# A change to a kernel

A Trainium2 kernel in raw Bass. Each change is traced through the code before it is run; then its result is given, and at the end why.

## The inputs

From the reference program:

~~~python
kernel_name = 'mk_adj_resnorm_d4_adj_256_762a5c'
~~~

The reference program's inputs, by name, type and shape:

~~~text
x: float32 [2708, 256]
adj: float32 [2708, 2708]
L0_gnn_gat_W: float32 [3, 256, 256]
L0_gnn_gat_a: float32 [3, 512, 1]
L0_gnn_edge_Wih: float32 [768, 256]
L0_gnn_edge_Whh: float32 [768, 256]
L0_gnn_edge_bih: float32 [768]
L0_gnn_edge_bhh: float32 [768]
L0_gnn_node_Wih: float32 [768, 256]
L0_gnn_node_Whh: float32 [768, 256]
L0_gnn_node_bih: float32 [768]
L0_gnn_node_bhh: float32 [768]
L1_gnn_W: float32 [256, 256]
L1_gnn_b: float32 [256]
L2_gnn_W: float32 [2, 256, 128]
L2_gnn_a: float32 [2, 256, 1]
L3_gnn_W: float32 [256, 256]
L3_gnn_a_src: float32 [4, 64]
L3_gnn_a_dst: float32 [4, 64]
L3_gnn_bias: float32 [256]
~~~

## The kernel

This version passes the check below. Parts that the changes do not touch are left out, as marked.

~~~python
from contextlib import ExitStack, contextmanager
import numpy as np
import concourse.bass as bass
from concourse import mybir
F32 = mybir.dt.float32
BF16 = mybir.dt.bfloat16
I32 = mybir.dt.int32
U8 = mybir.dt.uint8
ALU = mybir.AluOpType
ACT = mybir.ActivationFunctionType
AX_X = mybir.AxisListType.X
RMAX = bass.bass_isa.ReduceOp.max
P = 128
# ... lines 14 to 18 left out
T = -(-N // R)
TAIL = N - (T - 1) * R
RPC = 4
W = RPC * R
CW2 = RPC * R2
SIZES = (4, 4, 4, 3, 3, 4)
WIDE = 3
CH = len(SIZES)
FIRST_TILE = [sum(SIZES[:c]) for c in range(CH + 1)]
assert FIRST_TILE[CH] == T
QUADS = T // 4
LOADS = (QUADS + 1) // 2
H0, H2, H3 = 3, 2, 4
# ... lines 32 to 60 left out
        before = self.count
# ... lines 62 to 68 left out
def wid(c):
    return min(N, FIRST_TILE[c + 1] * R) - col(c)
def col(c):
    return FIRST_TILE[c] * R
def chunk_of(t):
    return max(c for c in range(CH) if FIRST_TILE[c] <= t)
def slot_of(t):
    return t - FIRST_TILE[chunk_of(t)]
def rows_in(c):
    return [kp(t) for t in range(FIRST_TILE[c], FIRST_TILE[c + 1])]
def blocks2(c):
    rows = min(CW2, N - c * CW2)
    return [min(R2, rows - r) for r in range(0, rows, R2)]
def rows_done(c):
    return min(N, CW2 * (c + 1))
def whole_after(c):
    return [t for t in range(T) if all((2 * r + 1) % N < rows_done(c) and (2 * r) % N < rows_done(c)
                                       for r in (t * R, min(N, t * R + R) - 1))
            and (2 * (t * R) // N == (2 * (min(N, t * R + R) - 1) + 1) // N or rows_done(c) == N)]
BATCH = [[t for t in whole_after(c) if c == 0 or t not in whole_after(c - 1)] for c in range(CH)]
ORDER = sum(BATCH, [])
assert sorted(ORDER) == list(range(T))
assert all(sum(len(b) for b in BATCH[:c + 1]) <= sum(len(blocks2(i)) for i in range(c + 1)) for c in range(CH))
def batch_end(b):
    return sum(len(i) for i in BATCH[:b + 1])
def wide(c):
    return min(WW, N - c * WW)
def before(m):
    return m // (T - 1) * T + m % (T - 1)
def strips_landed(n):
    return sum(16 * (H0 if j % T == T - 1 else 1) for j in range(n % 4, n + 1, 4))
def tiles_in(c):
    return len(rows_in(c))
class WideLoad:
    def __init__(self, i):
        self.i, self.buf = i, i % WIDE
        self.c, self.k = divmod(i, LOADS * 2)
        self.tiles = range(4 * self.k, min(4 * self.k + 4, T))
# ... lines 107 to 115 stand in the diff
    V, S, G, PE = nc.vector, nc.scalar, nc.gpsimd, nc.tensor
    e_rows = nc.dram_tensor("e_rows", (H0, T * R), F32).ap()
    d_rows = nc.dram_tensor("d_rows", (H0, T * R), F32).ap()
    m_rows = nc.dram_tensor("m_rows", (CH, H0 * W), F32).ap()
    r2_rows = nc.dram_tensor("r2_rows", (H2, T * R), F32).ap()
    r3_rows = nc.dram_tensor("r3_rows", (H3, T * R), F32).ap()
    adj_T = nc.dram_tensor("adj_T", (N, N), F32).ap()
    hw_rows = nc.dram_tensor("hw_rows", (N, H0 * D), F32).ap()
    heads2 = nc.dram_tensor("heads2", (H2 * N, C2), F32).ap()
    with ExitStack() as ctx:
        ARENA = 53208
        arena = ctx.enter_context(nc.sbuf_tensor("arena", [P, ARENA], F32))
        psum = ctx.enter_context(nc.psum_tensor("banks", [P, 8, 512], F32))
        top = [0]
        def sb(*shape, dt=F32):
            n = int(np.prod(shape))
            words = n if dt == F32 else (n + 1) // 2 if dt == BF16 else (n + 3) // 4
            a = arena[:, top[0]:top[0] + words]
            top[0] += words + words % 2
            assert top[0] <= ARENA, top[0]
            if dt != F32:
                a = a.bitcast(dt)[:, 0:n]
            if len(shape) > 1:
                names = "abcd"[:len(shape)]
                a = a.rearrange(f"p ({' '.join(names)}) -> p {' '.join(names)}", **dict(zip(names, shape)))
            return a
        def sem(name):
            return ctx.enter_context(nc.semaphore(name))
        ident = sb(P)
        ones = sb(P)
        zrow = sb(BANK, dt=BF16)
        xnat = sb(T, D)
        dn = sb(T)
        rowsum = sb(T)
# ... lines 150 to 170 left out
        has_neg = sb(1)
        has_neg_int = has_neg.bitcast(I32)
# ... lines 173 to 212 left out
        m_bc = sb(2, H0, W)
# ... lines 214 to 282 left out
        def bank(i, n=1):
            return psum[:, i:i + n, :].rearrange("p b n -> p (b n)")
# ... lines 285 to 298 left out
        steps = dict(A="transposed diag_ok at_ok mask_ok e21_free summed", C="relu_ok clamp_ok y_ok p_ok")
# ... lines 300 to 308 left out
        l2_scaled, l2_p, l2_mm, l2_read, l2_heads = (sem(f"l2_{s}") for s in ("scaled", "p", "mm", "read", "heads"))
# ... lines 310 to 312 left out
        den_log, nst_ok, nst_ps, nst_sb, m_out = (sem(s) for s in ("den_log", "nst_ok", "nst_ps", "nst_sb", "m_out"))
# ... lines 314 to 319 left out
        g_tps, g_tok, g_ready, g_pre, g_thok, g_tok2, g_nok = (
# ... lines 321 to 370 left out
        def head_of(n, h):
            c, t = divmod(n, T)
            if t < T - 1:
                return (E[0:R, n % 3, h, 0:wid(c)], m_bc[0:R, c % 2, h, 0:wid(c)], e_neg[0:R, h, t:t + 1], e6[0:R, h, t:t + 1])
            part = slice(h * GAP, (h + 1) * GAP)
            return E[part, n % 3, 0, 0:wid(c)], m_bc[part, c % 2, h, 0:wid(c)], e_tail[part, 1:2], e_tail[part, 0:1]
# ... lines 377 to 381 left out
        def shifts_there(eng, c):
            if c:
                eng.wait_ge(mbc_in, 16 * c)
            else:
                eng.wait_ge(nst_sb, H0)
        def h1_bank(t):
            return 4 + t % 4 if t < FIRST_TILE[CH - 1] else (1, 3, 5)[(t - FIRST_TILE[CH - 1]) % 3]
# ... lines 389 to 403 left out
        def empty(c, last, acc, width, dst):
            if not last:
                return V.tensor_copy(dst[:, FIRST_TILE[c]:FIRST_TILE[c + 1], :], acc[:, 0:tiles_in(c) * width].rearrange(
                    "p (r d) -> p r d", r=tiles_in(c)))
            nf = tiles_in(c) - 1
            V.tensor_copy(dst[:, FIRST_TILE[c]:T - 1, :], acc[:, 0:nf * width].rearrange("p (r d) -> p r d", r=nf))
            return V.tensor_copy(dst[0:TAIL, T - 1, :], acc[0:TAIL, nf * width:(nf + 1) * width])
        def wide_load(sp, i):
# ... lines 412 to 416 left out
            nf = tiles_in(ld.c) - (ld.c == CH - 1)
# ... lines 418 to 421 left out
        def row_load(sp, i):
            if i > RPC:
                sp.wait_ge(b_rowfree, i - RPC)
            load(sp, arow[0:kp(i), :], adj[i * R:i * R + kp(i), :], b_in)
        def unit_loads(sp, n):
            c, t = divmod(n, T)
            s, w = sw["C"], wid(c)
            if n >= 4:
                sp.wait_ge(s["p_ok"], n - 3)
            src = adj_T[t * R:t * R + kp(t), col(c):col(c) + w]
            if t == T - 1:
                for h in range(H0):
                    load(sp, strips[n % 4][h * GAP:h * GAP + TAIL, 0:w], src, s["blk_in"][n % 4])
                return
            load(sp, strips[n % 4][0:R, 0:w], src, s["blk_in"][n % 4])
            m = n - c
            if m >= 3:
                sp.wait_ge(s["mm_done"], before(m - 3) + 1)
            load(sp, hs[0:R, m % 3, :], hw_rows[t * R:(t + 1) * R, :], hs_in[m % 3])
# ... lines 441 to 448 left out
        def maxima_row(sp, c):
            nt = tiles_in(c)
            sp.wait_ge(nst_sb, H0 + c)
            load(sp, m_rows[c:c + 1, 0:H0 * nt * R].rearrange("a (k p) -> (a k) p", p=R), rows_s[0:H0 * nt, 0:R], m_out)
            sp.wait_ge(m_out, 16 * c)
            if c >= 2:
                sp.wait_ge(sw["C"]["relu_ok"], (H0 - 1) * T * (c - 1))
                sp.wait_ge(sw["C"]["clamp_ok"], T * (c - 1))
            load(sp, m_bc[:, c % 2, :, 0:wid(c)], m_rows[c:c + 1, 0:H0 * nt * R].rearrange(
# ... lines 458 to 469 left out
        def sp_rows(sp, k, dram, heads, bc):
            sp.wait_ge(rows[k][2], 2 if k == "d" else 1)
            load(sp, dram.rearrange("h (t p) -> (h t) p", p=R), (d_s if k == "d" else rows_s)[0:heads * T, 0:R], rows[k][3])
# ... lines 473 to 476 left out
            if k == "r3":
                for h in range(heads):
# ... lines 479 to 481 left out
        def _(sp):
# ... lines 483 to 495 left out
                load(sp, wcat2[:, kk, 0:D].rearrange("p (h f) -> p h f", h=H2), W2[:, f, :].rearrange("h k f -> k h f"),
                     late_in)
                load(sp, wcat3[:, kk, 0:D], W3[f, :], late_in)
                load(sp, w1n[:, kk, :], W1[f, :], late_in)
            load(sp, a2_bc.rearrange("p h s f -> p (h s f)"), flat(a2.rearrange("h f o -> (h f o)")), late_in)
            load(sp, a3_bc[:, 0].rearrange("p h f -> p (h f)"), flat(a_src.rearrange("h f -> (h f)")), late_in)
            load(sp, a3_bc[:, 1].rearrange("p h f -> p (h f)"), flat(a_dst.rearrange("h f -> (h f)")), late_in)
            load(sp, b1_bc, flat(b1), late_in)
            load(sp, b3_bc, flat(b3), late_in)
            diag = bass.AP(adj.tensor, 0, [[N + 1, R], [R * (N + 1), T - 1], [1, 1]])
            sp.dma_start(dn[0:R, 0:T - 1].unsqueeze(2), diag, allow_slow_non_contiguous=True).then_inc(late_in, 16)
            diag_tail = bass.AP(adj.tensor, (T - 1) * R * (N + 1), [[N + 1, TAIL], [1, 1]])
            sp.dma_start(dn[0:TAIL, T - 1:T], diag_tail, allow_slow_non_contiguous=True).then_inc(late_in, 16)
            for i in range(2, CH * LOADS * 2):
                wide_load(sp, i)
            stage_end(sp, "sp")
            def hw_store(t):
                nr = kp(t)
                sp.wait_ge(hw_first, t + 1)
                sp.wait_ge(hw_second, t + 1)
                load(sp, hw_rows[t * R:t * R + nr, :], hw_ring[0:nr, t % HWR, :], hw_out[t % HWR])
            def score_load(h):
                load(sp, e_bc[:, h, :], e_rows[h:h + 1, 0:N].partition_broadcast(P).rearrange("p a n -> p (a n)"),
                     e_rest if h else rows["e"][4])
            sp_rows(sp, "e", e_rows, H0, None)
            score_load(0)
            hw_store(0)
            sp.wait_ge(rows["d"][2], 2)
            load(sp, d_rows.rearrange("h (t p) -> (h t) p", p=R), d_s[0:H0 * T, 0:R], rows["d"][3])
            hw_store(1)
            for h in range(1, H0):
                score_load(h)
                hw_store(h + 1)
            for t in range(H0 + 1, T):
                hw_store(t)
# ... lines 531 to 539 stand in the diff
                c, t = divmod(n, T)
# ... lines 541 to 550 stand in the diff
                    sp.wait_ge(b_exp, H0 * T)
                    for i, (w, b) in enumerate(((e_Wih, e_bih), (e_Whh, e_bhh), (n_Wih, n_bih), (n_Whh, n_bhh))):
                        load(sp, g_wn[:, i], w.rearrange("(g p) k -> p g k", p=P), g_in)
                        load(sp, g_bias[:, i], b.partition_broadcast(P), g_in)
            sp.wait_ge(g_wok, 16)
            for n in range(UNITS):
                strip1(sp, n)
            stage_end(sp, "sp")
            sp_rows(sp, "r2", r2_rows, H2, r2_bc)
            outs = 0
            for c in range(CH):
                sp.wait_ge(l2_heads, H2 * sum(len(blocks2(i)) for i in range(c + 1)))
                full = sum(nr == R2 for nr in blocks2(c))
                for h in range(H2):
                    f, r0 = slice(h * C2, (h + 1) * C2), h * N + c * CW2
                    dst = heads2[r0:r0 + full * R2, :].rearrange("(t p) c -> p t c", p=R2)
                    for p0, p1 in ((0, 112), (112, R2)):
                        load(sp, dst[p0:p1], tmp[p0:p1, c * RPC:c * RPC + full, f], h2_out)
                        outs += 1
                    if full < len(blocks2(c)):
                        r1 = r0 + full * R2
                        for p0, p1 in ((0, 96), (96, blocks2(c)[-1])):
                            load(sp, heads2[r1 + p0:r1 + p1, :], tmp[p0:p1, c * RPC + full, f], h2_out)
                            outs += 1
                sp.wait_ge(h2_out, 16 * outs)
                if c:
                    sp.wait_ge(h2_back, 16 * batch_end(c - 1))
                for t in BATCH[c]:
                    load(sp, tmp2[0:kp(t), t, :], heads2.rearrange("(n g) c -> n (g c)", g=H2)[t * R:t * R + kp(t), :], h2_back)
            sp.wait_ge(l2_read, CH)
            sp.wait_ge(ln2_x, T)
            for n in range(3):
                strip3(sp, n)
            stage_end(sp, "sp")
# ... lines 585 to 612 left out
        def _(pool):
            link = Chain(pool, pool_link)
            G.memset(edge3, STEEP / 2 + 1.0).then_inc(const_ok, 1)
            G.memset(ones, 1.0)
# ... lines 617 to 641 left out
            def maxima(i, heads):
                pool.wait_ge(cm_in, i + 2)
                G.partition_all_reduce(cmax[:, 0:heads], cpart[:, 0:heads], P, RMAX).then_inc(cm_ok, 1)
# ... lines 645 to 673 left out
        def pe_project(pe, i, wcat, cols, between=None):
# ... lines 675 to 694 left out
            def node_sum(q):
# ... lines 696 to 698 left out
                return PE.matmul(bank(4)[:, 0:D], ones[0:kp(t), :], rhs, start=q == 0, stop=q == T - 1)
# ... lines 700 to 713 left out
        def pe_rows(k, src, heads, b=5):
            PE.transpose(bank(b)[0:heads * T, 0:P], src, ident[:, :]).then_inc(rows[k][1], 1)
# ... lines 716 to 718 left out
        def _(pe):
# ... lines 720 to 828 left out
            def maxima_turned(c):
                nt = tiles_in(c)
                pe.wait_ge(nst_ok, H0 + c)
                PE.transpose(bank(6)[0:H0 * nt, 0:P], nst[:, 0:H0 * nt], ident).then_inc(nst_ps, 1)
# ... lines 833 to 842 left out
            for h in range(H0):
                pe.wait_ge(nst_ok, h + 1)
                PE.matmul(bank(5 + h), ones, srow[:, 0, h * W:(h + 1) * W], start=True, stop=True).then_inc(nst_ps, 1)
            pe.wait_ge(hw_first, T)
            pe.wait_ge(hw_second, T)
            for n in range(UNITS):
# ... lines 849 to 854 left out
                elif c == 0:
# ... lines 856 to 861 left out
                                            E[0:R, n % 3, h, 0:wid(c)], start=t == 0 and h == 0, stop=False)
                        else:
                            ins = PE.matmul(bank(2 * (c % 2) + f)[:, 0:wid(c)], hs_tail[0:STACK, f * P:(f + 1) * P],
                                            E[0:STACK, n % 3, 0, 0:wid(c)], start=False, stop=True)
                ins.then_inc(s["mm_done"], 1)
                if t == 17 and c + 1 < CH:
                    maxima_turned(c + 1)
                if c == CH - 1 and 2 <= t < 18:
                    weights_turned(t - 2)
            pe.wait_ge(g_wok, 16)
            def gate_transposes(t):
                if t >= 2:
                    pe.wait_ge(g_tok, t - 1)
                for kk in range(KD):
                    ins = PE.transpose(bank(4 + t % 2)[:, kk * P:kk * P + kp(t)], xnat[0:kp(t), t, kk * P:(kk + 1) * P],
                                       ident[0:kp(t), 0:kp(t)])
                ins.then_inc(g_tps, 1)
            gate_transposes(0)
            pe.wait_ge(s["acc_free"], CH)
            for t in range(T):
                nr = kp(t)
                if t + 1 < T:
                    gate_transposes(t + 1)
                pe.wait_ge(g_tok, t + 1)
                for g in range(2):
                    if t:
                        pe.wait_ge(g_pre, 2 * t + g - 1)
                    wi, wh = g_wT[:, 2 * g], g_wT[:, 2 * g + 1]
                    rz, nh = bank(2 * g)[0:nr], bank(2 * g + 1)[0:nr]
                    for kk in range(KD):
                        X, Hh = (supT, esT)[g][:, kk, t * R:t * R + nr], sT[:, t % 2, kk, 0:nr]
                        PE.matmul(rz, X, wi[:, kk, 0:2 * D], start=kk == 0, stop=False)
                        PE.matmul(rz, Hh, wh[:, kk, 0:2 * D], start=False, stop=kk == 1)
                        PE.matmul(nh[:, 0:D], X, wi[:, kk, 2 * D:3 * D], start=kk == 0, stop=False, skip_group_check=True)
# ... lines 896 to 906 stand in the diff
                if chunk_of(t) == c:
                    pe.wait_ge(l1_mask, n + 1)
                for f in range(KD):
                    ins = PE.matmul(bank(2 * (c % 2) + f)[:, 0:wid(c)], xd[0:kp(t), t, f * P:(f + 1) * P],
                                    strips1[0:kp(t), n % 4, 0:wid(c)], start=t == 0, stop=t == T - 1)
                ins.then_inc(l1_mm, 1)
            def product_h1(t):
                pe.wait_ge(l1_raw, chunk_of(t) + 1)
                if h1_shared(t) is not None:
                    pe.wait_ge(l1_added, h1_shared(t) + 1)
                for kk in range(KD):
                    ins = PE.matmul(bank(h1_bank(t))[0:kp(t), 0:D], rawT1[:, kk, t * R:t * R + kp(t)], w1T[:, kk, :],
                                    start=kk == 0, stop=kk == KD - 1)
                ins.then_inc(l1_h1, 1)
            for n in range(UNITS):
                c, t = divmod(n, T)
                products_1(n)
                if c and 2 <= t < 2 + tiles_in(c - 1):
                    product_h1(FIRST_TILE[c - 1] + t - 2)
            pe.wait_ge(l1_added, FIRST_TILE[CH - 1])
            pe_project(pe, 1, wcat2, D + 2 * H2, lambda: [product_h1(t) for t in range(FIRST_TILE[CH - 1], T)])
            stage_end(pe, "pe")
            pe.wait_ge(fg_ok, 1)
            pe_rows("r2", smalls[:, 6, 0:H2 * T], H2)
            pe.wait_ge(l2_scaled, 1)
            for n in range(UNITS):
                c, t = divmod(n, T)
                b0 = 3 * (c % 2)
                if t == 0:
                    if c >= 2:
                        pe.wait_ge(l2_read, c - 1)
                    begun = set()
                for h in range(H2):
                    pe.wait_ge(l2_p, n * H2 + h + 1)
# ... lines 941 to 994 left out
        def act_project(act, i, between={}):
            xt_ps, xt_ok, proj_ps, proj_ok = projs[i]
            order = ORDER if i == 2 else range(T)
            for q, t in enumerate(order):
# ... lines 999 to 1003 left out
                S.copy(xT[:, q % 2, :, 0:kp(t)], psT[q % 2][:, 0:D].rearrange("p (k n) -> p k n", k=KD)[:, :, 0:kp(t)]
                       ).then_inc(xt_ok, 1)
            if i:
                act.wait_ge(sum_ps, i)
                S.copy(sum_bc, bank(4)[:, 0:D]).then_inc(sum_ok, 1)
        def act_rows(act, k, heads):
            act.wait_ge(rows[k][1], 2 if k == "d" else 1)
            dst, b = (d_s, 4) if k == "d" else (rows_s, 5)
            S.copy(dst[0:heads * T, :], bank(b)[0:heads * T, 0:P]).then_inc(rows[k][2], 1)
        def act_copy_sweep(act):
            s = sw["A"]
            def supports(c):
                act.wait_ge(s["mm_done"], (c + 1) * T)
                S.copy(supT[:, :, col(c):col(c) + wid(c)], bank(2 * (c % 2), 2).rearrange("p (f n) -> p f n", f=KD)[:, :, 0:wid(c)]
                       ).then_inc(s["acc_free"], 1)
            for n in range(UNITS):
# ... lines 1020 to 1024 left out
                S.copy(AT[0:kp(t), n % 4, 0:wid(c)], psT[n % 2][0:kp(t), 0:wid(c)]).then_inc(s["at_ok"], 1)
# ... lines 1026 to 1034 left out
        def _(act):
            for g in range(PAIRS):
                act.wait_ge(projs[0][0], g + 1)
                w = kp(2 * g) + kp(2 * g + 1)
                S.copy(supT[:, :, 2 * g * R:2 * g * R + w], psT[g % 2].rearrange("p (k n) -> p k n", k=KD)[:, :, 0:w]
                       ).then_inc(projs[0][1], 1)
            for c in range(-(-N // W)):
                lo, hi = c * W, min(N, c * W + W)
                act.wait_ge(u_mm, c + 1)
                S.copy(u_rows[:, lo:hi], bank(c % 2)[0:2 * H0, 0:hi - lo]).then_inc(u_sb, 1)
# ... lines 1045 to 1047 left out
            def node_copy(t):
# ... lines 1049 to 1051 left out
                S.copy(xT[:, t % 2, :, 0:kp(t)], psT[t % 2][:, 0:D].rearrange("p (k n) -> p k n", k=KD)[:, :, 0:kp(t)]
                       ).then_inc(xt_ok, 1)
            def second_part(t):
                act.wait_ge(proj_ps, t + 1)
                if t >= HWR:
                    act.wait_ge(hw_out[t % HWR], 16 * (t // HWR))
                S.copy(hw_ring[0:kp(t), t % HWR, BANK:H0 * D], bank(2 * (t % 3) + 1)[0:kp(t), 0:H0 * D - BANK]).then_inc(hw_second, 1)
            def node_step(t):
                if t + 1 < T:
                    node_copy(t + 1)
                second_part(t)
            node_copy(0)
            node_copy(1)
            all_here(act, "act")
            s = sw["C"]
            negative = act.value_load(has_neg_int[0:1, 0:1])
            def weights(i, h, general):
                j = place(i, h)
                if general:
                    for q in range(4):
                        act.wait_ge(gen_free, j * 4 + q + 1)
                        if j < FIRST and q == 0:
                            load(act, arow, adj[i * R:(i + 1) * R, :], gen_in)
                        load(act, d_bc, d_rows[h:h + 1, q * (N // 4):(q + 1) * (N // 4)].partition_broadcast(P).rearrange(
                            "p a n -> p (a n)"), gen_in)
                act.wait_ge(b_negm, j + 1)
                S.activation(srow[0:kp(i), j % 2, :], srow[0:kp(i), j % 2, :], ACT.Exp, bias=negm[0:kp(i), h, i:i + 1],
                             accum_out=den[0:kp(i), h, i:i + 1]).then_inc(b_exp, 1)
            def denominators(c):
                nt = tiles_in(c)
                act.wait_ge(b_exp, H0 * (FIRST_TILE[c] + nt))
                S.activation(lden[:, 0:H0 * nt].rearrange("p (h t) -> p h t", h=H0), den[:, :, FIRST_TILE[c]:FIRST_TILE[c] + nt], ACT.Ln,
                             scale=float(H0)).then_inc(den_log, 1)
            def maxima_out(c):
                nt = tiles_in(c)
                act.wait_ge(nst_ps, H0 + c)
                S.copy(rows_s[0:H0 * nt, :], bank(6)[0:H0 * nt, 0:P]).then_inc(nst_sb, 1)
            def distances(n, general):
# ... lines 1090 to 1096 stand in the diff
                if n < 3:
                    for q in range(max(0, 2 * n - 1), 2 * n + 1):
                        act.wait_ge(hw_out[q], 16 * len(range(q, T, HWR)))
                if t == T - 1 and c == 0:
# ... lines 1101 to 1107 stand in the diff
                act.wait_ge(s["clamp_ok"], n + 1)
                e = E[0:R, n % 3, :, 0:wid(c)] if t < T - 1 else E[0:STACK, n % 3, 0, 0:wid(c)]
                S.activation(e, e, ACT.Exp, scale=-1.0).then_inc(s["y_ok"], 1)
            def weights_copied(n):
                i, kk, g0 = n // 4, n // 2 % 2, 3 * (n % 2)
                act.wait_ge(g_wps, n + 1)
                S.copy(g_wT[:, i, kk, g0 * P:(g0 + 3) * P], bank(4 + n % 2)[:, 0:3 * P]).then_inc(g_wok, 1)
            def sums(c):
                act.wait_ge(s["mm_done"], (c + 1) * T)
                S.copy(esT[:, :, col(c):col(c) + wid(c)], bank(2 * (c % 2), 2).rearrange("p (f n) -> p f n", f=KD)[:, :, 0:wid(c)]
                       ).then_inc(s["acc_free"], 1)
            def all_units(general):
                second_part(0)
                act_rows(act, "e", H0)
                act_rows(act, "d", H0)
                for t in range(1, EARLY):
                    node_step(t)
                if general:
                    act.wait_ge(rows["d"][3], 16)
                for h in range(H0):
                    for i in range(RPC):
                        j = place(i, h)
                        for t in beside(j):
                            if t < T - 1:
                                node_step(t)
                        weights(i, h, general)
# ... lines 1134 to 1154 stand in the diff
                    if c == CH - 1 and 4 <= t < 20:
                        weights_copied(t - 4)
                    if n + 1 < UNITS and general:
                        distances(n + 1, general)
                sums(CH - 1)
            with act.If(negative != 0):
                all_units(True)
            with act.Else():
                all_units(False)
            def roots(b):
                cols = slice(*BATCHES[b])
                act.wait_ge(ln_var, b + 1)
                S.activation(rstd[:, cols], rstd[:, cols], ACT.Sqrt).then_inc(ln_std, 1)
            def scaled_rows(t):
                act.wait_ge(ln0_x, t + 1)
                S.activation(xd[0:kp(t), t, :], xnat[0:kp(t), t, :], ACT.Copy, scale=rowsum[0:kp(t), t:t + 1]).then_inc(ln0_xd, 1)
            def gate_copy(t):
                act.wait_ge(g_tps, t + 1)
                if t >= 2:
                    act.wait_ge(g_ready, 2 * t - 2)
                S.copy(sT[:, t % 2, :, 0:kp(t)], bank(4 + t % 2)[:, 0:D].rearrange("p (i n) -> p i n", n=P)[:, :, 0:kp(t)]
                       ).then_inc(g_tok, 1)
            gate_copy(0)
            act.wait_ge(deg_in, 1)
            S.activation(degs, degs, ACT.Sqrt).then_inc(deg_out, 1)
            for t in range(T):
                nr = kp(t)
                for lo, hi in BATCHES[1:]:
                    if t == lo + 2:
                        roots(BATCHES.index((lo, hi)) - 1)
                for g in range(2):
                    if g and t + 1 < T:
                        gate_copy(t + 1)
                    act.wait_ge(g_pre, 2 * t + g + 1)
                    S.activation(g_th[0:nr], g_rz[0:nr], ACT.Tanh, scale=0.5).then_inc(g_thok, 1)
                    act.wait_ge(g_tok2, 2 * t + g + 1)
                    S.activation(g_n[0:nr], g_t[0:nr], ACT.Tanh).then_inc(g_nok, 1)
                    for k in normed_at(t, g):
                        scaled_rows(k)
            roots(2)
            for k in left_over():
                scaled_rows(k)
            def roots_1(c):
                act.wait_ge(ln_var, len(BATCHES) + c + 1)
                cols = slice(FIRST_TILE[c], FIRST_TILE[c + 1])
                S.activation(rstd[:, cols], rstd[:, cols], ACT.Sqrt).then_inc(ln_std, 1)
            for c in range(CH):
                act.wait_ge(l1_mm, (c + 1) * T)
                S.copy(rawT1[:, :, col(c):col(c) + wid(c)], bank(2 * (c % 2), 2).rearrange("p (f n) -> p f n", f=KD)[:, :, 0:wid(c)]
                       ).then_inc(l1_raw, 1)
                if c < CH - 1:
                    roots_1(c)
# ... lines 1207 to 1212 stand in the diff
            act_rows(act, "r2", H2)
            def heads_out(c):
                act.wait_ge(l2_read, c + 1)
                for r, nr in enumerate(blocks2(c)):
                    for h in range(H2):
                        k = r * H2 + h
                        o = tmp[0:nr, c * RPC + r, h * C2:(h + 1) * C2]
                        S.activation(o, o, ACT.Copy, scale=dd2[0:nr, k // 3, k % 3:k % 3 + 1]).then_inc(l2_heads, 1)
            def elus(b):
                act.wait_ge(h2_back, 16 * batch_end(b))
                lo = batch_end(b - 1)
                for k, t in enumerate(BATCH[b], lo):
                    S.activation(tmp[0:kp(t), k, :], tmp2[0:kp(t), t, :], ACT.Relu, scale=-1.0).then_inc(act_own, 1)
                act.wait_ge(act_own, batch_end(b))
                for k, t in enumerate(BATCH[b], lo):
                    S.activation(tmp2[0:kp(t), t, :], tmp2[0:kp(t), t, :], ACT.Relu).then_inc(elu_pos, 1)
                for k, t in enumerate(BATCH[b], lo):
                    S.activation(tmp[0:kp(t), k, :], tmp[0:kp(t), k, :], ACT.Exp, scale=-1.0).then_inc(elu_exp, 1)
            def roots_2(b):
                act.wait_ge(ln_var, LN1 + b + 1)
                for t in BATCH[b]:
                    ins = S.activation(rstd[:, t:t + 1], rstd[:, t:t + 1], ACT.Sqrt)
                ins.then_inc(ln_std, 1)
            for c in range(CH):
                heads_out(c)
                if c < CH - 1:
                    elus(c)
                if c < CH - 2:
                    roots_2(c)
            act_project(act, 2, {2: lambda: roots_2(CH - 2), 6: lambda: elus(CH - 1), 12: lambda: roots_2(CH - 1)})
            stage_end(act, "act")
            factors(1, H3)
            act_rows(act, "r3", H3)
            for nr, ts in FULL:
                ins = S.copy(g3[0:nr, ts], smalls[0:nr, 5, 0:H3 * T].rearrange("p (h t) -> p t h", h=H3)[:, ts].unsqueeze(
# ... lines 1248 to 1261 left out
            def masked(n):
# ... lines 1263 to 1266 left out
                S.activation(mask3[0:kp(t), n % 3, 0:wide(c)], strips3[0:kp(t), n % 3, 0:wide(c)], ACT.Relu,
                             bias=ones[0:kp(t), 0:1], scale=-1.0).then_inc(l3_mask, 1)
            def chunk_out(c):
# ... lines 1270 to 1272 left out
                for k in range(RAW3):
                    S.copy(rawT3[:, k, 0:wide(c)], bank(2 * k, 2)[:, 0:wide(c)]).then_inc(l3_read, 1)
# ... lines 1275 to 1330 left out
        def _(dve):
# ... lines 1332 to 1362 left out
            def row_sums(ld):
# ... lines 1364 to 1370 left out
                nf = tiles_in(ld.c) - (ld.c == CH - 1)
                ins = V.tensor_reduce(rpart[0:R, FIRST_TILE[ld.c]:FIRST_TILE[ld.c] + nf, ld.k], ablk[0:R, ld.buf, 0:nf, 0:ld.width], AX_X, ALU.add)
# ... lines 1373 to 1378 left out
            for n in range(UNITS):
# ... lines 1380 to 1390 left out
                if c == 1 and t in (6, 9, 13, 17):
                    late_vectors((6, 9, 13, 17).index(t))
# ... lines 1393 to 1420 left out
            def row_head(i, h, general):
                j, nr = place(i, h), kp(i)
                bias = mbias_first[:, i] if i < RPC else mbias
                if h == 0 and i >= RPC:
                    dve.wait_ge(b_diag, i - RPC + 1)
                    link(V.tensor_scalar(mbias[0:nr, :], arow[0:nr, :], 0.0, NEG, ALU.is_equal, ALU.mult))
                    if not general:
                        dve.sem_inc(b_rowfree, 1)
                if j >= 2:
                    dve.wait_ge(b_exp, j - 1)
                sl = j % 2
                link(V.tensor_tensor_reduce(out=srow[0:nr, sl, :], in0=bias[0:nr, :], in1=e_bc[0:nr, h, :], scale=1.0,
                                            scalar=3 * NEG, op0=ALU.add, op1=ALU.max, accum_out=mrow[0:nr, sl:sl + 1]))
                if general:
                    for q in range(4):
                        cols = slice(q * (N // 4), (q + 1) * (N // 4))
                        dve.wait_ge(gen_in, 16 * (gen_loads(j) + q + (2 if j < FIRST else 1)))
                        glink(V.scalar_tensor_tensor(d_bc[0:nr], arow[0:nr, cols], 0.0, d_bc[0:nr], ALU.is_lt, ALU.mult))
                        glink(V.tensor_tensor(srow[0:nr, sl, cols], srow[0:nr, sl, cols], d_bc[0:nr], ALU.add))
                        dve.sem_inc(gen_free, 1)
                    glink(V.tensor_reduce(mrow[0:nr, sl:sl + 1], srow[0:nr, sl, :], AX_X, ALU.max))
                V.tensor_scalar(negm[0:nr, h, i:i + 1], mrow[0:nr, sl:sl + 1], -1.0, None, ALU.mult).then_inc(b_negm, 1)
                if general and h == H0 - 1 and i >= RPC:
                    dve.sem_inc(b_rowfree, 1)
            def shifts(c):
                nt = tiles_in(c)
                dve.wait_ge(b_negm, H0 * (FIRST_TILE[c] + nt))
                dve.wait_ge(den_log, c + 1)
                flat = lambda a: a[:, 0:H0 * nt].rearrange("p (h t) -> p h t", h=H0)
                ins = V.tensor_tensor(flat(nst), flat(lden), negm[:, :, FIRST_TILE[c]:FIRST_TILE[c] + nt], ALU.subtract)
                if c:
                    ins.then_inc(nst_ok, 1)
                    return
                link(ins)
                for h in range(H0):
# ... lines 1456 to 1461 stand in the diff
            def arguments(n):
                c, t = divmod(n, T)
                w = wid(c)
                if t == 0:
                    shifts_there(dve, c)
                if n >= 3:
                    dve.wait_ge(s["mm_done"], n - 2)
                dve.wait_ge(s["blk_in"][n % 4], strips_landed(n))
                for h in range(H0):
                    if t < T - 1:
                        part, step = slice(0, R), e_step[0:R, h, t:t + 1]
                    else:
                        part = slice(h * GAP, (h + 1) * GAP)
                        step = e_tail[part, 2:3]
                    ins = V.tensor_scalar(head_of(n, h)[0], strips[n % 4][part, 0:w], 0.0, step, ALU.is_lt, ALU.mult)
                ins.then_inc(gen_arg, 1)
                dve.wait_ge(gen_arg, 2 * n + 1)
                for h in range(H0):
                    out, source, _, _ = head_of(n, h)
                    ins = V.tensor_tensor(out, source, out, ALU.subtract)
                ins.then_inc(gen_arg, 1)
            def clamped(n, general):
                c, t = divmod(n, T)
# ... lines 1485 to 1495 stand in the diff
                for g in range(2):
                    V.tensor_tensor(g_brz[:, g], g_bias[:, 2 * g, 0:2 * D], g_bias[:, 2 * g + 1, 0:2 * D], ALU.add)
                    V.tensor_copy(g_bnh[:, g, 0:D], g_bias[:, 2 * g, 2 * D:])
                    V.tensor_copy(g_bnh[:, g, D:], g_bias[:, 2 * g + 1, 2 * D:])
            def weighted(n):
                c, t = divmod(n, T)
                w = wid(c)
                dve.wait_ge(s["blk_in"][n % 4], strips_landed(n))
                dve.wait_ge(s["y_ok"], n + 1)
                if t < T - 1:
                    e, a = E[0:R, n % 3, :, 0:w], strips[n % 4][0:R, 0:w].unsqueeze(1).to_broadcast([R, H0, w])
                else:
                    e, a = E[0:STACK, n % 3, 0, 0:w], strips[n % 4][0:STACK, 0:w]
                V.tensor_tensor(e, e, a, ALU.mult).then_inc(s["p_ok"], 1)
            def all_units(general):
                for t in range(EARLY):
                    first_part(t)
                dve.wait_ge(rows["e"][4], 16)
                for h in range(H0):
                    if h == 1:
                        dve.wait_ge(e_rest, 16 * (H0 - 1))
                    for i in range(RPC):
                        row_head(i, h, general)
                        for t in beside(place(i, h)):
                            first_part(t)
                shifts(0)
# ... lines 1522 to 1529 stand in the diff
                        arguments(n + 1)
                        clamped(n + 1, general)
                    weighted(n)
                    if n + 1 < UNITS and not general:
                        clamped(n + 1, general)
                    if c == CH - 1 and t == 6:
                        gate_biases()
                    if n == 8:
                        dve.wait_ge(tail_in, 16 * 3 * H0)
                        V.tensor_scalar(e_tail[:, 1:2], e_tail[:, 0:1], -1.0, None, ALU.mult).then_inc(tail_ready, 1)
                        dve.wait_ge(tail_ready, 1)
# ... lines 1541 to 1547 stand in the diff
                    dve.sem_inc(gen_free, 1)
                    all_units(True)
            with dve.Else():
                all_units(False)
            zero = smalls[:, 7, 0:T]
            for nr, ts in FULL:
                ins = V.tensor_tensor(rowsum[0:nr, ts], rowsum[0:nr, ts], dn[0:nr, ts], ALU.add)
            link(ins)
            link(V.tensor_scalar(zero, rowsum, 0.0, None, ALU.is_equal))
            dve.sem_inc(deg_in, 1)
            dve.wait_ge(deg_out, 1)
            link(V.tensor_tensor(rowsum, rowsum, zero, ALU.add))
            link(V.reciprocal(rowsum, rowsum))
            link(V.tensor_scalar(zero, zero, -1.0, 1.0, ALU.mult, ALU.add))
            link(V.tensor_tensor(rowsum, rowsum, zero, ALU.mult))
            for nr, ts in FULL:
                ins = V.tensor_scalar(dflag[0:nr, ts], dn[0:nr, ts], 1.0, 0.0, ALU.add, ALU.is_gt)
            link(ins)
            def variances(b):
                lo, hi = BATCHES[b]
                for t in range(lo, hi):
                    ins = V.bn_aggr(mv[0:kp(t), t, :], bnst[0:kp(t), t, :])
                link(ins)
                full = slice(lo, min(hi, T - 1))
                ins = V.tensor_scalar(rstd[0:R, full], mv[0:R, full, 1], EPS, None, ALU.add)
                if hi == T:
                    ins = V.tensor_scalar(rstd[0:TAIL, T - 1:T], mv[0:TAIL, T - 1:T, 1], EPS, None, ALU.add)
                ins.then_inc(ln_var, 1)
            def normed_0(t):
                for b, (lo, hi) in enumerate(BATCHES):
                    if t == lo:
                        dve.wait_ge(ln_std, b + 1)
                        link(V.reciprocal(rstd[:, lo:hi], rstd[:, lo:hi]))
                x = xnat[0:kp(t), t, :]
                V.tensor_scalar(x, x, mv[0:kp(t), t, 0:1], rstd[0:kp(t), t:t + 1], ALU.subtract, ALU.mult).then_inc(ln0_x, 1)
# ... lines 1583 to 1595 left out
            for t in range(T):
                nr = kp(t)
                X = xnat[0:nr, t, :]
                for g in range(2):
                    dve.wait_ge(g_ready, 2 * t + g + 1)
                    V.tensor_tensor(g_rz[0:nr], bank(2 * g)[0:nr], g_brz[0:nr, g], ALU.add)
                    V.tensor_tensor(g_nh[0:nr], bank(2 * g + 1)[0:nr], g_bnh[0:nr, g], ALU.add).then_inc(g_pre, 1)
                    dve.wait_ge(g_pre, 2 * t + g + 1)
                    if g == 0 and t:
                        link(stats(t - 1))
                    if g == 1 and t in [hi for _, hi in BATCHES]:
                        variances([hi for _, hi in BATCHES].index(t))
# ... lines 1608 to 1636 left out
            def variances_1(c):
                tiles = range(FIRST_TILE[c], FIRST_TILE[c + 1])
# ... lines 1639 to 1644 left out
            def normed_1(t):
                c = chunk_of(t)
                if t == FIRST_TILE[c]:
                    dve.wait_ge(ln_std, len(BATCHES) + c + 1)
                    r = rstd[:, FIRST_TILE[c]:FIRST_TILE[c + 1]]
# ... lines 1650 to 1652 left out
            for n in range(begun, UNITS):
                c, t = divmod(n, T)
                masks(n)
                if c and 3 <= t < 3 + tiles_in(c - 1):
                    ins = tile1(FIRST_TILE[c - 1] + t - 3)
                    if t == 2 + tiles_in(c - 1):
                        link(ins)
                        variances_1(c - 1)
                if c and 12 <= t < 12 + tiles_in(c - 1):
                    normed_1(FIRST_TILE[c - 1] + t - 12)
            for t in range(FIRST_TILE[CH - 1], T):
# ... lines 1664 to 1666 left out
            def last_normed():
                for t in range(FIRST_TILE[CH - 1], T):
                    normed_1(t)
            def factors(i, heads, own, oth):
                sm = lambda j: smalls[:, j, 0:heads * T].rearrange("p (h t) -> p h t", h=heads)
# ... lines 1672 to 1676 left out
                link(V.tensor_reduce(cpart[0:R, 0:heads], sm(0)[0:R, :, 0:T - 1], AX_X, ALU.max))
                V.tensor_tensor(cpart[0:TAIL, 0:heads], cpart[0:TAIL, 0:heads], sm(0)[0:TAIL, :, T - 1], ALU.max
                                ).then_inc(cm_in, 1)
                dve.wait_ge(cm_ok, i + 2)
                cb = cmax[:, 0:heads].unsqueeze(2).to_broadcast([P, heads, T])
# ... lines 1682 to 1860 left out
~~~

## The check

Each version is built for the chip and then run in the instruction-level simulator with its race detector on. The run must end, and the outputs must be finite and agree with the reference within bounds. A version can fail by a data race, a semaphore race, a deadlock, NaN or inf, wrong values, a read of memory that it has not written, or a refusal by the build. The simulator fills memory that was never written with NaN and refuses most reads of bytes that still belong to an earlier tile.

## Change 1, to the kernel above

~~~diff
--- before.py
+++ after.py
@@ -107,9 +107,16 @@
         self.width = sum(kp(t) for t in self.tiles)
         self.units_after = self.c * T + self.tiles[-1] + 1
         self.landed = sum(16 if j // (LOADS * 2) < CH - 1 else 32 for j in range(self.buf, i + 1, WIDE))
+ROWS = (range(4, 8), range(8, 12), range(12, 16), range(16, 19), range(19, T), range(0))
 def side_slot(c, t):
-    if c + 1 < CH and t // 4 < tiles_in(c + 1):
-        return FIRST_TILE[c + 1] + t // 4, t % 4
+    heads = H0 * len(ROWS[c])
+    if heads == 4 * H0:
+        slots = [4 * (j // H0) + j % H0 + (c == 0) for j in range(heads)]
+    else:
+        slots = [j * 13 // 8 for j in range(heads)]
+    if t in slots:
+        j = slots.index(t)
+        return ROWS[c][j // H0], j % H0
     return None, 3
 def build(nc, x, adj, gat_W, gat_a, e_Wih, e_Whh, e_bih, e_bhh, n_Wih, n_Whh, n_bih, n_bhh,
           W1, b1, W2, a2, W3, a_src, a_dst, b3, out):
@@ -531,9 +538,10 @@
             for i in range(HWR):
                 sp.wait_ge(hw_out[i], 16 * len(range(i, T, HWR)))
             sp.wait_ge(b_negm, FIRST)
-            for n in range(3):
+            for n in range(2):
                 unit_loads(sp, n)
             row_load(sp, RPC)
+            unit_loads(sp, 2)
             sp.wait_ge(rows["d"][3], 16)
             tail_loads(sp)
             for n in range(3, UNITS):
@@ -541,10 +549,10 @@
                 unit_loads(sp, n)
                 if c + 1 < CH:
                     i, h = side_slot(c, t)
-                    if h == 0 and t:
+                    if h == 0 and i != ROWS[c][0]:
                         row_load(sp, i)
-                    if t == 17 and c + 2 < CH:
-                        row_load(sp, FIRST_TILE[c + 2])
+                    if t == 17 and len(ROWS[c + 1]):
+                        row_load(sp, ROWS[c + 1][0])
                     if t == 20:
                         maxima_row(sp, c + 1)
                 if c == CH - 2 and t == 18:
@@ -896,11 +904,13 @@
                         ins = PE.matmul(nh[:, D:2 * D], Hh, wh[:, kk, 2 * D:3 * D], start=False, stop=kk == 1,
                                         skip_group_check=True)
                     ins.then_inc(g_ready, 1)
-            pe.wait_ge(g_pre, 2 * T)
+            pe.wait_ge(g_pre, 2 * T - 1)
             def products_1(n):
                 c, t = divmod(n, T)
                 if c == 0:
                     pe.wait_ge(ln0_xd, t + 1)
+                if t == 0 and c == 1:
+                    pe.wait_ge(g_pre, 2 * T)
                 if t == 0 and c >= 2:
                     pe.wait_ge(l1_raw, c - 1)
                 pe.wait_ge(l1_in[n % 4], 16 * (n // 4 + 1))
@@ -1090,7 +1100,7 @@
                 c, t = divmod(n, T)
                 if general:
                     act.wait_ge(gen_arg, 2 * n + 2)
-                elif t == 0:
+                elif n == 1 or t == 0 and c:
                     shifts_there(act, c)
                 if n >= 3 and not general:
                     act.wait_ge(s["mm_done"], n - 2)
@@ -1101,7 +1111,13 @@
                     act.wait_ge(tail_ready, 1)
                 for h in range(H0 - 1):
                     out, source, neg, _ = head_of(n, h)
+                    if n == 0 and not general:
+                        act.wait_ge(nst_ps, h + 1)
+                        source = bank(5 + h)
                     S.activation(out, out if general else source, ACT.Relu, bias=neg).then_inc(s["relu_ok"], 1)
+            def spread_copy():
+                act.wait_ge(nst_ps, 1)
+                S.copy(m_bc[:, 0, 0, :], bank(5)).then_inc(nst_sb, 1)
             def exponentials(n):
                 c, t = divmod(n, T)
                 act.wait_ge(s["relu_ok"], (H0 - 1) * (n + 1))
@@ -1134,21 +1150,23 @@
                 denominators(0)
                 S.activation(sum_bc[:, P:P + 1], ones[:, 0:1], ACT.Exp)
                 node_step(T - 1)
-                act.wait_ge(nst_ps, 1)
-                S.copy(m_bc[:, 0, 0, :], bank(5)).then_inc(nst_sb, 1)
+                if general:
+                    spread_copy()
                 distances(0, general)
                 act.wait_ge(w1T_ok, 1)
                 S.copy(w1T.rearrange("p k f -> p (k f)"), bank(4)[:, 0:KD * D])
                 for n in range(UNITS):
                     c, t = divmod(n, T)
                     exponentials(n)
+                    if n == 0 and not general:
+                        spread_copy()
                     if n + 1 < UNITS and not general:
                         distances(n + 1, general)
                     if c and t == 2:
                         sums(c - 1)
                     if t and side_slot(c, t - 1)[1] < H0:
                         weights(*side_slot(c, t - 1), general)
-                    if c + 1 < CH and t == 4 * tiles_in(c + 1):
+                    if c + 1 < CH and t == 16:
                         denominators(c + 1)
                     if c + 1 < CH and t == 19:
                         maxima_out(c + 1)
@@ -1207,6 +1225,7 @@
             act_project(act, 1, {2: lambda: roots_1(CH - 1)})
             stage_end(act, "act")
             def factors(i, heads):
+                S.activation(has_neg[:, 0:1], ones[:, 0:1], ACT.Exp)
                 act.wait_ge(fg_in, i + 1)
                 S.activation(smalls[:, 4:7, 0:heads * T], smalls[:, 0:3, 0:heads * T], ACT.Exp).then_inc(fg_ok, 1)
             factors(0, H2)
@@ -1456,6 +1475,7 @@
                     V.tensor_tensor(srow[:, 0, h * W:(h + 1) * W].rearrange("p (t n) -> p t n", t=RPC),
                                     ident.unsqueeze(1).to_broadcast([P, RPC, P]),
                                     nst[:, h * RPC:(h + 1) * RPC].unsqueeze(2).to_broadcast([P, RPC, P]), ALU.mult).then_inc(nst_ok, 1)
+            def spread_copies():
                 for h in (2, 1):
                     dve.wait_ge(nst_ps, h + 1)
                     V.tensor_copy(m_bc[:, 0, h, :], bank(5 + h)).then_inc(nst_sb, 1)
@@ -1485,11 +1505,14 @@
                 if general:
                     dve.wait_ge(gen_arg, 2 * n + 2)
                 else:
-                    if t == 0:
+                    if n == 1 or t == 0 and c:
                         shifts_there(dve, c)
                     if n >= 3:
                         dve.wait_ge(s["mm_done"], n - 2)
                 out, source, _, score = head_of(n, H0 - 1)
+                if n == 0 and not general:
+                    dve.wait_ge(nst_ps, H0)
+                    source = bank(5 + H0 - 1)
                 V.tensor_scalar(out, out if general else source, score, 0.0, ALU.subtract, ALU.max).then_inc(s["clamp_ok"], 1)
             def gate_biases():
                 dve.wait_ge(g_in, 128)
@@ -1522,8 +1545,11 @@
                 for q in range(HWR):
                     dve.wait_ge(hw_out[q], 16 * len(range(q, T, HWR)))
                 if general:
+                    spread_copies()
                     arguments(0)
                 clamped(0, general)
+                if not general:
+                    spread_copies()
                 for n in range(UNITS):
                     c, t = divmod(n, T)
                     if n + 1 < UNITS and general:
@@ -1541,7 +1567,7 @@
                     i, h = side_slot(c, t)
                     if h < H0:
                         row_head(i, h, general)
-                    if c + 1 < CH and t == 4 * tiles_in(c + 1):
+                    if c + 1 < CH and t == 16:
                         shifts(c + 1)
             with link.either():
                 with dve.If(negative != 0):
~~~

### Trace

**1. Hunks in order.**
- `ROWS`, `side_slot`: which softmax row and head run beside which unit.
- SP: `row_load(sp, RPC)` now precedes `unit_loads(sp, 2)`; row loads follow `ROWS` (`arow`, `b_in`, `b_rowfree`).
- PE: the wait on `g_pre` is 2T-1, and 2T moves to unit c=1, t=0 (banks 0-3).
- ACT `distances`: unit 0 reads banks 5 and 6 directly; `shifts_there` moves to n=1; `spread_copy` (bank 5 to `m_bc`, `nst_sb`) becomes a function.
- ACT loop: `spread_copy` moves after `exponentials(0)`; `denominators` is at t=16.
- ACT `factors`: a dummy Exp into `has_neg`.
- DVE: `spread_copies` is split out of `shifts(0)`; `clamped(0)` reads bank 7; `shifts` is at t=16.

**2. Slot table.** `SIZES` sums to 22, so T=22 and `FIRST_TILE` = 0,4,8,12,15,18,22. `ROWS` covers 4-7, 8-11, 12-15, 16-18, 19-21, none. Slots for c=0 are 1,2,3,5,6,7,9,10,11,13,14,15. For c=1 and 2 they are 0,1,2,4,5,6,8,9,10,12,13,14. For c=3 and 4, `j*13//8` gives 0,1,3,4,6,8,9,11,13, all distinct. For c=5 `heads` is 0, the list is empty and (None, 3) results. Every row appears once, in ascending order, three heads each.

**3. Do the statistics exist before use?** `denominators(c+1)` waits `b_exp` >= H0*(FIRST_TILE+nt). For c+1 = 1..5 that is 24, 36, 45, 54, 66. Rows finished by ACT t=16 give 24, 36, 48, 57, 66. The latest slot is 15, whose `weights` is called at t=16 above `denominators` in the same trip. DVE runs `row_head` at 15 and `shifts` at 16. PE calls `maxima_turned(c + 1)` at t=17, ACT `maxima_out` at 19 and SP `maxima_row` at 20. The sequence holds for three-tile chunks too.

**4. Can `arow` be overwritten or starve?** Row i waits `b_rowfree >= i - RPC`. The DVE increment after row i-1 brings the count to i-4. Row 5 is loaded at SP n=5, waiting for 1, which DVE gives in unit 1, or in the general branch in unit 3. SP has by then issued units 0-5, so DVE unit 1 has its strip. Row 8 is loaded at c=0, t=17, waiting for 4; row 7 starts at slot 13. Row 17 at c=3, t=4 waits for 13, given by row 16 at t=0, or in the general branch at t=3. The first row of each list in `ROWS` is excluded by `i != ROWS[c][0]` and loaded once, row 4 by `row_load(sp, RPC)` before the loop and the others at t=17; `len(ROWS[5])` is 0. No double and no missing load.

**5. General branch at the tight slots.** DVE at c=3, t=3 in `row_head(16,2)` waits for `gen_in` from ACT `weights` in ACT unit 4. ACT first needs `clamp_ok` for unit 4, and `clamped(n + 1, general)` ran at the top of DVE unit 3. That needs strip 4, which SP issues before its row-load wait. No cycle. `b_exp >= j-1` for slot 4 needs the head of slot 1, exponentiated in ACT unit 2; that is behind. Slot 1 of a new chunk needs only the previous chunk's last row.

**6. SP start.** `sp.wait_ge(b_negm, FIRST)` still precedes both loads. The swap exchanges only loads to different buffers and semaphores (`b_in`; `blk_in[2]`, `hs_in[2]`). Nothing before the swap waits on unit 2.

**7. PE early start.** Gates with g=0 use banks 0 and 1, g=1 uses 2 and 3. The count 2T-1 is reached when t=21, g=0 has been read by DVE; banks 2 and 3 may still be read. `products_1` for c=0 writes `bank(2 * (c % 2) + f)` = 0 and 1. At n=22 it would write 2 and 3, and `pe.wait_ge(g_pre, 2 * T)` stands before that. `product_h1` starts at c=1, t=2, after the same wait. Operands `xd` and `strips1` keep their own waits `ln0_xd` and `l1_in`. Closed.

**8. Unit 0 from PSUM, non-general.** PE writes banks 5, 6, 7, each incrementing `nst_ps`. ACT waits 1 then 2 and reads 5 then 6; DVE waits `H0` = 3 and reads 7. `wid(0)` is 512, one full bank, matching `E[0:R, 0, h, 0:512]`. The operands are fp32, with one PSUM tensor on each instruction, legal for both engines.

**9. `nst_sb` and a possible cycle.** ACT: `distances(0)`, `exponentials(0)` (waits `clamp_ok` 1), `spread_copy`, `distances(1)` (waits `nst_sb` 3). DVE: `clamped(0)` without `nst_sb`, two copies, `weighted(0)` (waits `y_ok` 1), `clamped(1)` (waits 3). Increments total 1+2 = 3, none behind a wait for 3. In the general branch both engines copy before `arguments(0)` and `distances(0)`. Deadlock is excluded. Later reads of `m_bc[:, 0]` at n>=1 follow the n==1 wait; its refill for chunk 2 waits for chunk 0's relu and clamp counts.

**10. Bank 6 seen from two engines.** ACT `distances(0)`, h=1, reads bank 6. DVE `spread_copies` reads 7, then bank 6. Is there an order between them? DVE has waited only on `nst_ps` and `hw_out`; `relu_ok` is not waited on. So two reads of one bank are unordered. The Trainium skill's PSUM page says simultaneous reads by ScalarE and VectorE of one bank and quadrant also collide. By content there is no data race, since neither writes. By time, ACT can start bank 5 after the first matmul and bank 6 after the second, while DVE waits for the third, then does a bank-7 clamp and a bank-7 copy before touching bank 6. At about 570 ns per ACT read and 660 ns per DVE read, bank 6 is normally left by ACT before DVE arrives. The exception is ACT reaching `distances(0)` late, after `node_step(T-1)`. This stays a hazard on the chip, and a possible report if the detector counts unordered read pairs.

**11. Later writers of banks 5-7 and of `srow`.** `maxima_turned(1)` writes bank 6 at unit 17; both earlier reads precede DVE `shifts(1)` and the ACT `denominators(1)` that it waits for. `srow` slot 0, holding the spread diagonal, is rewritten by `row_head(4,0)` in DVE unit 1, after `nst_ps` 3 was observed. Closed.

**12. Dummy Exp into `has_neg`.** `value_load` of it precedes the unit loops; the write comes after `stage_end(act, "act")` of a later layer. `ones` was written at the start. The values become e, finite. The printed lines show no later read of `has_neg`. The repeat in `factors(1)` is the same engine, separated by self-waits such as `act_own`. Closed on the printed lines.

**13. Weighing.** Slot arithmetic, `arow` recycling, `g_pre` and `nst_sb` all close. The riskiest new access is the direct bank read in unit 0: the data order is closed by `act.wait_ge(nst_ps, h + 1)` and `dve.wait_ge(nst_ps, H0)`. The open remainder is the read-read pair on bank 6, unlikely to overlap in time. The forecast is a pass, with a bank conflict as the main alternative.

Verdict before the run: it passes the check (chance of passing: 73 in 100).

### Result

The version failed with a data race.

~~~text
PsumBankConflict: PSUM bank conflict (core 0): DVE READ(banks) and the earlier Activation READ(banks) both use PSUM bank 6, partitions 0-31, and nothing orders them: the earlier instruction is Activation instruction #349 and engine DVE is only synchronized with Activation instructions through #347.
Prior Instruction I-12290 : ACT Activation wait:S[nst_ps]>=2 out=[dt.float32@arena_set+48986:[[53208, 128], [1, 512]]] in=[dt.float32@banks_set+3072:[[4096, 128], [1, 512]], dt.float32@arena_set+23206:[[53208, 128], [1, 1]], 1, 0] func=ActivationFunctionType.Relu  update:S[C_relu_ok]++1
Current Instruction I-19336 : DVE TensorCopy wait:S[nst_ps]>=2 out=[dt.float32@arena_set+43610:[[53208, 128], [1, 512]]] in=[dt.float32@banks_set+3072:[[4096, 128], [1, 512]]]  update:S[nst_sb]++1
~~~

## Trying a fix

Step 10 found this pair: `Activation instruction #349` is the bank-6 Relu of `distances(0)`, while DVE, synchronized only through #347, copies bank 6 to `m_bc`. A repair can make the non-general copies wait for `relu_ok` `H0 - 1`; the general branch copies before its Relus.

~~~diff
--- before.py
+++ after.py
@@ -1550,4 +1550,5 @@
                 clamped(0, general)
                 if not general:
+                    dve.wait_ge(s["relu_ok"], H0 - 1)
                     spread_copies()
                 for n in range(UNITS):
~~~

Unit 0 raises `relu_ok` twice, the second time on the bank-6 Relu, so the copy follows that read. Those Relus need `nst_ps`, not `nst_sb`, and `clamp_ok` is raised before the new wait, so no cycle forms. Relus of unit 1 wait for `nst_sb` 3 and thus follow this wait. Bank 5 is read by ACT alone and bank 7 by DVE alone. The remaining risk is a later fault that the first one hid, in the early product start or the dummy Exp. Chance of passing: 84 in 100.

The patched version passed the check.

The run confirms that the bank conflict is gone and that no other fault shows; the patched version was not run on a chip. The wait on `relu_ok` cures the fault. It stands before both copies, so it also holds back the bank-7 copy, which needs no order against ACT, and that overlap is given up. Placed inside `spread_copies`, just before the h = 1 copy and kept out of the general branch, it would be narrower.

## Why change 1 failed

The rule that decides is in the message and on the PSUM page: two engines on one bank and quadrant must be ordered, reads included. Before the change ACT took only bank 5 and DVE only 7 and 6.

On a chip the skill page says such reads, if they overlap, raise `PSUM_COLLISION` and mostly return wrong data. The hardware does not stall them, so the hazard is real. How often they would overlap: not run.

The trace in hindsight. Step 10 found the exact pair, "two reads of one bank are unordered", and cited the collision rule. It kept the pair as a hazard on the chip, but discounted it with "bank 6 is normally left by ACT before DVE arrives". That is an estimate from per-instruction times. DVE's `hw_out` waits do put `clamped(0)` after the second part of `node_step(T-1)`, since the last store waits for `hw_second`, but they say nothing of the Relus that follow it.

"By content there is no data race, since neither writes" was the wrong test for PSUM. Step 13 repeated the error by calling the pair "unlikely to overlap in time" and forecasting a pass.

On recount, the slot table, the `b_exp` thresholds, the `b_rowfree` counts, the `g_pre` wait of 2T-1 and the `nst_sb` total of 3 stand. The trace named no second fault, and the patched version showed none.

To carry over. When a change makes an engine read a PSUM bank directly instead of its SBUF copy, list every access by another engine to the same bank and quadrant, reads and writes alike, and require that semaphores order each against the new read, directly or through a chain of waits. Estimated instruction times do not replace that order.
